# A change to a kernel

A Trainium2 kernel in raw Bass. Each change is traced through the code before it is run; then its result is given, and at the end why.

## The inputs

The reference program's inputs, by name, type and shape:

~~~text
x: float32 [16, 128, 128]
ctx_1024: float32 [16, 128, 128]
g_xattn: float32 [2]
g_ffn: float32 [2]
L0_xattn_w_q: float32 [128, 128]
L0_xattn_b_q: float32 [128]
L0_xattn_w_k: float32 [128, 128]
L0_xattn_b_k: float32 [128]
L0_xattn_w_v: float32 [128, 128]
L0_xattn_b_v: float32 [128]
L0_xattn_w_o: float32 [128, 128]
L0_xattn_b_o: float32 [128]
L0_ffn_gate_w: float32 [128, 64]
L0_ffn_shared_gate_w: float32 [128, 1]
L0_ffn_shared_gate_up_w: float32 [128, 512]
L0_ffn_shared_down_w: float32 [256, 128]
L0_ffn_expert_gate_up_w: float32 [64, 128, 128]
L0_ffn_expert_down_w: float32 [64, 64, 128]
L1_xattn_Wq: float32 [128, 128]
L1_xattn_bq: float32 [128]
L1_xattn_Wk: float32 [128, 128]
L1_xattn_bk: float32 [128]
L1_xattn_Wv: float32 [128, 128]
L1_xattn_bv: float32 [128]
L1_xattn_Wo: float32 [128, 128]
L1_xattn_bo: float32 [128]
L1_ffn_W: float32 [128, 128]
L1_ffn_b: float32 [128]
L1_ffn_V_r: float32 [128, 32]
L1_ffn_C: float32 [128, 32]
~~~

## The kernel

This version passes the check below. Parts that the changes do not touch are left out, as marked.

~~~python
from contextlib import ExitStack
import numpy as np
import concourse.bass as bass
from concourse import mybir
F32 = mybir.dt.float32
F16 = mybir.dt.float16
BF16 = mybir.dt.bfloat16
I32 = mybir.dt.int32
I16 = mybir.dt.int16
ALU = mybir.AluOpType
ACT = mybir.ActivationFunctionType
AXX = mybir.AxisListType.X
P = 128
NB = 16
D = 128
T = NB * P
HEADS, DH = 16, 8
G = 4
J = 4
SCALE = float(DH) ** -0.5
EXPERTS, TOPK, CAP = 64, 8, 64
FE = 64
FS = 256
SLOTS = EXPERTS * CAP
EG = 16
NG = EXPERTS // EG
DIG = 8
CH = NG * DIG
ROW = 256
EPS = 1e-5
C_ID, C_TRI, C_QUAD, C_OWN, C_DIG, C_TOK, C_TOK8 = 0, 128, 256, 260, 276, 284, 300
NCONST = 316
def shape_constants():
    c = np.zeros((P, NCONST), np.float32)
    p = np.arange(P)
    c[:, C_ID:C_ID + P] = np.eye(P)
    c[:, C_TRI:C_TRI + P] = p[:, None] < p[None, :]
    for j in range(J):
        c[:, C_QUAD + j] = p // 32 == j
    c[:, C_OWN:C_OWN + EG] = p[:, None] % EG == np.arange(EG)[None, :]
    c[:, C_DIG:C_DIG + DIG] = np.arange(DIG)
    c[:, C_TOK:C_TOK + NB] = p[:, None] + P * np.arange(NB)[None, :] + 1
    c[:, C_TOK8:C_TOK8 + NB] = TOPK * (p[:, None] + P * np.arange(NB)[None, :]) - TOPK * np.arange(NB)[None, :] - 1
    return c
def program(nc, x, ctx, consts, wqkvo, bcol, brow, gates, gate_w, sgu, sdown, egu, edown,
            ffn_wt, ffn_vt, ffn_ct, out):
    with ExitStack() as es:
        def sb(name, shape, dt=F32):
            return es.enter_context(nc.sbuf_tensor(name, shape, dt))
        def sem(name):
            return es.enter_context(nc.semaphore(name))
        bank = [es.enter_context(nc.psum_tensor(f"bank{i}", [P, 512], F32)) for i in range(8)]
        table = nc.dram_tensor("token_table", (T + 1, ROW), F32).ap()
        parts = nc.dram_tensor("expert_parts", (T * TOPK, D), F32).ap()
        X = sb("X", [P, NB, D])
        CON = sb("CON", [P, NCONST])
        W = sb("W", [P, 2, 4, D])
        BC = sb("BC", [P, 2, 3])
        NBO = 3 * D
        BIG = sb("BIG", [P, 8192])
        BR = BIG[:, 0:NBO]
# ... lines 62 to 64 left out
        GT = sb("GT", [P, 4])
        TH = sb("TH", [P, 4])
# ... lines 67 to 70 left out
        DIGS = sb("DIGS", [P, NG, DIG, EG], I16)
        ones_d = sb("ones_d", [P, G, 32])
        ident = CON[:, C_ID:C_ID + P]
        CXB = sb("CXB", [P, 2, D])
        XN = sb("XN", [P, 2, D])
        XC = sb("XC", [P, 2, 2 * D])
        HL = sb("HL", [P, 2, 2, P], F16)
        SEL = sb("SEL", [P, 2, 2, G, P], F16)
        QS = sb("QS", [P, 512], F16)
        STORE_A = sb("STORE_A", [P, 2048])
        STORE_B = sb("STORE_B", [P, 2048])
        QM = STORE_A[:, :].bitcast(F16).rearrange("p (b g j q) -> p b g j q", b=2, g=G, j=J)
        KS = sb("KS", [P, 2, G, P], F16)
        VM = sb("VM", [P, 2, G, D])
        VM_p = VM[:, :, :, :].rearrange("p b g d -> p b (g d)")
        VM_blocks = [bass.AP(v.tensor, v.offset, [v.ap[0], [32, J], [D + DH, G], [1, DH]]) for v in (VM_p[:, 0, :], VM_p[:, 1, :])]
        NM = sb("NM", [P, G, J], BF16)
        E = STORE_B[:, :].rearrange("p (g n) -> p g n", g=G)
        RD = sb("RD", [P, D])
        CN = sb("CN", [P, 2, D])
        STATS = sb("STATS", [P, 2, 6])
        MV = sb("MV", [P, NB, 2])
        MV_now = sb("MV_now", [P, 2])
        RS3 = sb("RS3", [P, NB, 1])
        RS = RS3[:, :, 0]
        VE = sb("VE", [P, NB])
        TB = sb("TB", [P, NB, ROW])
        XNT = sb("XNT", [P, T])
        GW = sb("GW", [P, EXPERTS + 1])
        SGU = sb("SGU", [P, 2 * FS])
        SD = sb("SD", [P, 2, D])
        EGU = sb("EGU", [P, EXPERTS, 2 * FE])
        ED = sb("ED", [P, EXPERTS // 2, D])
        ROUTE = sb("ROUTE", [P, 4, NB, EXPERTS])
        LG = ROUTE[:, 0, :, :]
        LM = sb("LM", [P, NB, EXPERTS])
        MASK = sb("MASK", [P, NB, EXPERTS], BF16)
        POS = ROUTE[:, 1, :, :]
        COUNT = ROUTE[:, 2, :, :]
        SLOT3 = ROUTE[:, 3, :, :].rearrange("p n e -> p (n e)").bitcast(I16).rearrange("p (w n e) -> p w n e", w=2, n=NB)
        SLOT, HI = SLOT3[:, 0, :, :], SLOT3[:, 1, :, :]
        LOW = sb("LOW", [P, NB, EXPERTS], I16)
        TOP = sb("TOP", [P, NB, 8])
        SUMS = sb("SUMS", [P, NB])
        SG = sb("SG", [P, NB])
        HOT = BIG[:, :].bitcast(F16).rearrange("p (w n g s e) -> p w n g s e", w=2, n=NB, g=NG, s=DIG)
        GA = BIG[:, :].rearrange("p (c r) -> p c r", r=ROW)
        IDX = sb("IDX", [P, NG, DIG, EG])
        IDF = sb("IDF", [P, CH])
        IDI = sb("IDI", [P, CH], I32)
        OWNP = sb("OWNP", [P, DIG, 2, EG])
        WD = sb("WD", [P, CH, 2])
        DST = sb("DST", [P, CH], I32)
        XG = STORE_A[:, :].rearrange("p (b s n) -> p b s n", b=2, s=DIG)
        TG = sb("TG", [P, 512])
        H1 = sb("H1", [P, 512])
        AH = sb("AH", [P, EG // 2, 2, CAP])
        YT = sb("YT", [P, DIG, DIG, EG // 2, 2])
        YS = ROUTE[:, :, :, :].rearrange("p a n e -> p (a n e)").rearrange("p (c d) -> p c d", d=D)
        TS_ = STORE_B[:, 0:1024].rearrange("p (c n) -> p c n", c=2)
        HS = STORE_B[:, 1024:2048].rearrange("p (c n) -> p c n", c=2)
        SH = sb("SH", [P, 4, D])
        PART = YS[:, 0:2 * TOPK, :].rearrange("p (b k) d -> p b (k d)", b=2)
        HALF = H1[:, :]
        QUARTER = TG[:, 0:256]
        YSUM = sb("YSUM", [P, 2, D])
        STATS_T = sb("STATS_T", [P, 2, 6])
        MV_T = sb("MV_T", [P, 2, 2])
        VAR_T = sb("VAR_T", [P, 2, 1])
        RS_T = sb("RS_T", [P, 2, 1])
        minus_half = sb("minus_half", [P, NB])
        FIRST = sb("FIRST", [1, 1])
        NTOP = sb("NTOP", [P, NB])
        TOPX = sb("TOPX", [P, NB, TOPK])
        ZERO = PART[:, 0, :]
        WF = sb("WF", [P, D])
        FWT = sb("FWT", [P, D])
        FVC = sb("FVC", [32, 2, D])
        zrow = sb("zrow", [1, ROW])
        OT = EGU[:, 0:8, :].rearrange("p (b n) d -> p b n d", b=2)
# ... lines 151 to 156 left out
        gates_done = sem("gates_done")
        max_mm, max_got, score_mm, exp_done, pv_mm = (sem(n) for n in ("max_mm", "max_got", "score_mm", "exp_done", "pv_mm"))
        xn_done, tr_mm, xc_done = sem("xn_done"), sem("tr_mm"), sem("xc_done")
        qk_mm, hi_done, split_done = sem("qk_mm"), sem("hi_done"), sem("split_done")
        qs_mm, q_stacked = sem("qs_mm"), sem("q_stacked")
        q_masked, q_masked3 = sem("q_masked"), sem("q_masked3")
        ks_mm, k_stacked = sem("ks_mm"), sem("k_stacked")
        v_mm, v_done = sem("v_mm"), sem("v_done")
        recip_done, ctx_done, o_mm, x_done, stat_done, mv_done = (
            sem(n) for n in ("recip_done", "ctx_done", "o_mm", "x_done", "stat_done", "mv_done"))
# ... lines 167 to 191 left out
        def wait(eng, semaphore, value):
            if isinstance(value, int) and value <= 0:
                return
            eng.wait_ge(semaphore, value)
        def over_batches(eng, layer, step, peeled=1):
            def pair(i, last):
                for p in range(2):
                    step(i, p, NB * layer + 2 * i + p, last)
            pair(0, False)
            with eng.Fori(1, NB // 2 - peeled) as i:
                pair(i, False)
            for i in range(NB // 2 - peeled, NB // 2):
                pair(i, i == NB // 2 - 1)
        block = es.enter_context(nc.Block())
        @block.sync
        def _(sp):
            sp.dma_start(X[:, 0:4, :], x_v[:, 0:4, :]).then_inc(ld_x[0], 16)
            sp.dma_start(CON[:, :], consts).then_inc(ld_con, 16)
            def ctx_tile(i, p, B, last):
                wait(sp, tr_mm, B - 1)
                b = i * 2 + p
                sp.dma_start(CXB[:, p, :], ctx_v[b, :, :]).then_inc(cx_in[p], 16)
# ... lines 214 to 222 left out
            def later_loads(b):
                ne, nk = EXPERTS // NB, EXPERTS // 2 // NB
                sp.dma_start(EGU[:, bass.ds(b * ne, ne), :], egu_v[b, :, :, :]).then_inc(ld_moe, 16)
                sp.dma_start(ED[:, bass.ds(b * nk, nk), :], edown_v[b, :, :, :]).then_inc(ld_moe, 16)
                sp.dma_start(parts_z[b, :, :], ZERO).then_inc(zero_st, 16)
# ... lines 228 to 242 left out
            def parts_tile(i, p, n):
                if isinstance(n, int):
                    wait(sp, p_first, n - 1)
                else:
                    wait(sp, p_step, 2 * n - 7)
                sp.dma_start(PART[:, p, :], parts_v[i * 2 + p, :, :]).then_inc(p_in[p], 16)
# ... lines 249 to 264 left out
            def rsqrt_of_variances(turn, lo, hi):
                pool.wait_ge(e_var, turn)
                pool.tensor_tensor(RS[:, lo:hi], VE[:, lo:hi], minus_half[:, lo:hi], ALU.pow).then_inc(e_rs, 1)
# ... lines 268 to 311 left out
            def tile_sum(i, p, n):
                pool.wait_ge(p_in[p], i * 16 + 16)
                wait(pool, p_sum, n - 2)
                pool.tensor_tensor(HALF[:, :], PART[:, p, 0:512], PART[:, p, 512:1024], ALU.add).then_inc(p_step, 1)
                pool.wait_ge(p_step, n * 2 - 3)
                pool.tensor_tensor(QUARTER[:, :], HALF[:, 0:256], HALF[:, 256:512], ALU.add).then_inc(p_step, 1)
                pool.wait_ge(p_step, n * 2 - 2)
                wait(pool, p_x, n - 1)
                pool.tensor_tensor(YSUM[:, p, :], QUARTER[:, 0:128], QUARTER[:, 128:256], ALU.add).then_inc(p_sum, 1)
            def tile_rsqrt(p, n):
                pool.wait_ge(p_var, n + 1)
                wait(pool, xn_done, n + (NB - 1))
                pool.tensor_tensor(RS_T[:, p, :], VAR_T[:, p, :], minus_half[:, 0:1], ALU.pow).then_inc(p_rs, 1)
# ... lines 325 to 336 left out
        def _(pe):
            def output_biases():
                pe.wait_ge(ld_w, 16)
                pe.wait_ge(ld_ffn, 48)
                for layer in range(2):
                    pe.matmul(bank[3][:, layer * D:(layer + 1) * D], BC[:, layer, 2:3].to_broadcast([P, P]),
                              W[:, layer, 3, :], start=True, stop=True)
                pe.matmul(bank[3][:, 2 * D:3 * D], FVC[:, 0, :], FVC[:, 1, :], start=True, stop=True).then_inc(bias_mm, 1)
            def transposes(layer, i, p, B, o=7):
                wait(pe, xn_done, B + 1)
                pe.wait_ge(cx_in[p], i * 16 + (NB // 2 * layer + 1) * 16)
                if o == 7:
                    wait(pe, split_done, B)
                    wait(pe, x_done, B - 3)
                pe.transpose(bank[o][:, 0:D], XN[:, p, :], ident)
                pe.transpose(bank[o][:, D:2 * D], CXB[:, p, :], ident).then_inc(tr_mm, 1)
            def v_project(layer, p, B, o=7):
                pe.matmul(bank[o][:, 0:D], XC[:, p, D:2 * D], W[:, layer, 2, :], start=True, stop=True).then_inc(v_mm, 1)
            def qk_project(layer, p, B, o=7):
                wait(pe, xc_done, B + 1)
                for which in range(2):
                    mm = pe.matmul(bank[o][:, (1 + which) * D:(2 + which) * D], W[:, layer, which, :],
                                   XC[:, p, which * D:(which + 1) * D], start=True, stop=True)
                mm.then_inc(qk_mm, 1)
            def stack(which, done, o=4):
                for g in range(G):
                    for part in range(2):
                        mm = pe.matmul(bank[o][:, g * P:(g + 1) * P], SEL[:, which, part, g, :], HL[:, which, part, :],
                                       start=(part == 0), stop=(part == 1))
                mm.then_inc(done, 1)
            def q_stack(B):
                wait(pe, split_done, B + 1)
                wait(pe, k_stacked, B)
                stack(0, qs_mm)
            def k_stack(B):
                wait(pe, q_stacked, B + 1)
                stack(1, ks_mm)
            def max_pass(p, g, B):
                if g == 0:
                    wait(pe, q_masked, B + 1)
                    wait(pe, q_masked3, B + 1)
                    wait(pe, k_stacked, B + 1)
                wait(pe, max_got, B * 4 + (g - 1))
                for j in range(J):
                    mm = pe.matmul(bank[g % 2][:, j * P:(j + 1) * P], QM[:, p, g, j, :], KS[:, p, g, :],
                                   start=True, stop=True)
                mm.then_inc(max_mm, 1)
            def scores(p, g, B):
                wait(pe, exp_done, B * 4 + (g - 1))
                t = bank[2 + g % 2]
                pe.matmul(t[:, :], KS[:, p, g, :], QM[:, p, g, :, :], start=True, stop=False)
                wait(pe, max_got, B * 4 + (g + 1))
                for j in range(J):
                    mm = pe.matmul(t[:, j * P:(j + 1) * P], NM[:, g, j:j + 1].to_broadcast([P, P]), negid_b[:, :],
                                   start=False, stop=(j == J - 1))
                mm.then_inc(score_mm, 1)
            def weighted(p, g, B):
                if g == 0:
                    wait(pe, ctx_done, B - 1)
                    wait(pe, v_done, B + 1)
                wait(pe, exp_done, B * 4 + (g + 1))
                acc = bank[5 + p]
                for j in range(J):
                    pe.matmul(acc[32 * j:32 * j + 32, 0:P], VM[:, p, g, 32 * j:32 * j + 32],
                              E[:, g, j * P:(j + 1) * P], start=(g == 0), stop=(g == G - 1), skip_group_check=True)
                for j in range(J):
                    mm = pe.matmul(acc[32 * j:32 * j + 32, P:2 * P], ones_d[:, g, :], E[:, g, j * P:(j + 1) * P],
                                   start=False, stop=(g == G - 1), skip_group_check=True)
                mm.then_inc(pv_mm, 1)
            def o_project(layer, p, B, read, value):
                wait(pe, ctx_done, B + 1)
                wait(pe, read, value)
                off = layer * D
                pe.matmul(bank[7][:, 0:D], CN[:, p, :], W[:, layer, 3, :], start=True, stop=False)
                pe.matmul(bank[7][:, 0:D], ones_b[:, :], B3[:, off:off + D], start=False, stop=True).then_inc(o_mm, 1)
            def transposed_tiles(layer, m):
                pe.wait_ge(e_xn, 4 * layer + m + 1)
                wait(pe, e_xt, 4 * layer + m)
                for n in range(4):
                    mm = pe.transpose(bank[4][:, n * P:(n + 1) * P], TB[:, 4 * m + n, 0:D], ident)
                mm.then_inc(e_tr, 1)
            def logits(m):
                pe.wait_ge(ld_shared, 48)
                pe.wait_ge(e_xt, m + 1)
                for n in range(4):
                    t = 4 * m + n
                    mm = pe.matmul(bank[m][:, n * 65:(n + 1) * 65], XNT[:, t * P:(t + 1) * P], GW[:, :],
                                   start=True, stop=True)
                mm.then_inc(m_lg, 1)
            def last_products(m):
                pe.wait_ge(e_xt, 4 + m + 1)
                for n in range(4):
                    t = 4 * m + n
                    pe.matmul(bank[m][:, n * P:(n + 1) * P], XNT[:, t * P:(t + 1) * P], WF[:, :],
                              start=True, stop=False)
                    mm = pe.matmul(bank[m][:, n * P:(n + 1) * P], ones_b[:, :], B3[:, 2 * D:NBO],
                                   start=False, stop=True)
                mm.then_inc(f_mm, 1)
            next_products = (logits, last_products)
            def attention(layer):
                B0 = NB * layer
                pe.wait_ge(ld_con, 16)
                transposes(layer, 0, 0, B0)
                if layer == 0:
                    pe.wait_ge(ld_w0, 32)
                else:
                    pe.wait_ge(ld_w, 16)
                qk_project(layer, 0, B0)
# ... lines 445 to 450 left out
                stack(1, ks_mm, 5)
                pe.wait_ge(v_done, B0 + 1)
                qk_project(layer, 1, B0 + 1, 6)
                if layer == 0:
# ... lines 455 to 461 left out
                def step(i, p, B, last):
                    q = 1 - p
                    end = last and p == 1
                    first = isinstance(i, int) and i == 0 and p == 0
                    for g in range(G):
                        if layer == 0 and first and g == 0:
                            pe.wait_ge(bias_set, 2)
                        if g < 2:
                            max_pass(p, g + 2, B)
                        elif not end:
                            max_pass(q, g - 2, B + 1)
                        if g < 3:
                            scores(p, g + 1, B)
                        elif not end:
                            scores(q, 0, B + 1)
                        if g == 3 and layer == 0 and isinstance(i, int) and B == 1:
                            pe.wait_ge(bias_set, 3)
                        if g == 3 and not first:
                            if not last:
                                o_project(layer, q, B - 1, split_done, B + 3)
                            elif p == 0:
                                o_project(layer, q, B - 1, v_done, B + 2)
                            else:
                                o_project(layer, q, B - 1, x_done, B - 1)
                        if g > 0:
                            weighted(p, g - 1, B)
                        elif not first:
                            weighted(q, G - 1, B - 1)
                        if g == 0 and not end:
                            k_stack(B + 1)
                        if g == 0 and not last:
                            transposes(layer, i + 1, p, B + 2)
                        if g == 1 and not last:
                            qk_project(layer, p, B + 2)
                        if g == 1 and not end:
                            if last:
                                wait(pe, x_done, B - 1)
                            v_project(layer, q, B + 1)
                        if g == 3 and not last:
                            q_stack(B + 2)
                        if end and g < 3:
                            if g == 0:
                                pe.wait_ge(k_stacked, B + 1)
                            transposed_tiles(layer, g)
                        if end and g > 1:
                            pe.wait_ge(max_got, 4 * B + g + 1)
                            next_products[layer](g - 2)
                over_batches(pe, layer, step)
                weighted(1, G - 1, B0 + NB - 1)
                o_project(layer, 1, B0 + NB - 1, x_done, B0 + NB - 1)
                pe.wait_ge(exp_done, 4 * (B0 + NB))
                next_products[layer](2)
            attention(0)
            def shared_up(m, c):
                for w in range(2):
                    pe.matmul(bank[4 * c + w][:, :], SGU[:, (2 * w + c) * P:(2 * w + c + 1) * P],
                              XNT[:, m * 512:(m + 1) * 512], start=True, stop=True).then_inc(h_mm, 1)
            def shared_down(m):
                pe.wait_ge(h_act, 2 * m + 2)
                for n in range(4):
                    for c in range(2):
                        mm = pe.matmul(bank[4][:, n * P:(n + 1) * P], HS[:, c, n * P:(n + 1) * P], SD[:, c, :],
                                       start=(c == 0), stop=(c == 1))
                mm.then_inc(h_dn, 1)
            pe.wait_ge(m_mask, 2)
            chosen = MASK[:, 0:8, :]
            pe.wait_ge(ctx_done, NB)
            pe.matmul(bank[6][:, :], tri_b[:, :], chosen, start=True, stop=False)
            for t in range(7):
                pe.matmul(bank[6][:, (t + 1) * 64:512], ones_b[:, :], MASK[:, t:t + 1, :].to_broadcast([P, 7 - t, 64]),
                          start=False, stop=False)
            pe.matmul(bank[6][:, :], off_b[:, :], chosen, start=False, stop=True).then_inc(m_pos, 1)
            transposed_tiles(0, 3)
            pe.wait_ge(x_done, NB)
            for t in range(8):
                pe.matmul(bank[7][:, :], ones_b[:, :], MASK[:, t:t + 1, :].to_broadcast([P, 8, 64]),
                          start=(t == 0), stop=False)
            logits(3)
            def token_numbers(t):
                pe.wait_ge(m_hot, t + 1)
                for g in range(NG):
                    mm = pe.matmul(bank[5][:, g * P:(g + 1) * P], HOT[:, 0, t, g, :, :],
                                   HOT[:, 1, t, g, :, :], start=(t == 0 and g == 0),
                                   stop=(t == NB - 1), skip_group_check=True)
                return mm
# ... lines 547 to 558 left out
            def expert_in(g):
                pe.wait_ge(g_in[g], 16 * DIG)
                for h in range(2):
                    if g == 1:
                        pe.wait_ge(g_xt, h + 1)
                    elif g > 1:
                        pe.wait_ge(g_ys, 2 * (g - 2) + h + 1)
                    for s in range(4):
                        mm = pe.transpose(bank[6 + h][:, s * P:(s + 1) * P], GA[:, g * DIG + 4 * h + s, 0:D], ident)
                    mm.then_inc(g_tr, 1)
            def expert_up(g):
                pe.wait_ge(g_xt, 2 * g + 2)
                wait(pe, g_act, g)
                for k in range(EG // 2):
                    for w in range(2):
                        for u in range(2):
                            e = 2 * k + u
                            mm = pe.matmul(bank[2 + w][64 * u:64 * u + 64, k * CAP:(k + 1) * CAP],
                                           EGU[:, EG * g + e, w * FE:(w + 1) * FE],
                                           XG[:, g % 2, :, :].rearrange("p s (a e) -> p s a e", e=EG)[:, :, :, e],
                                           start=True, stop=True)
                mm.then_inc(g_up, 1)
            def expert_down(g):
                pe.wait_ge(g_act, g + 1)
                wait(pe, g_yt, g)
                for k in range(EG // 2):
                    mm = pe.matmul(bank[k // 4][:, k % 4 * P:(k % 4 + 1) * P], ED[:, g * (EG // 2) + k, :],
                                   AH[:, k, :, :], start=True, stop=True)
                mm.then_inc(g_dn, 1)
            def expert_back(g):
                pe.wait_ge(g_yt, g + 1)
                pe.wait_ge(g_xt, (4, 6, 8, 8)[g])
                for h in range(2):
                    if g == 3:
                        pe.wait_ge(g_ys, 4 + h + 1)
                    for s in range(4):
                        mm = pe.transpose(bank[6 + h][:, s * P:(s + 1) * P],
                                          YT[:, 4 * h + s, :, :, :].rearrange("p a k u -> p (a k u)"), ident)
                    mm.then_inc(g_bk, 1)
# ... lines 598 to 633 left out
            pe.wait_ge(h_sh, 3)
            shared_up(3, 1)
            shared_down(3)
            pe.wait_ge(g_xt, 2 * NG)
            pe.wait_ge(g_ys, 2 * NG)
            attention(1)
            transposed_tiles(1, 3)
            last_products(3)
        @block.scalar
        def _(act):
            act.dma_start(W[:, 0, :, :], wqkvo[:, 0, :, :]).then_inc(ld_w0, 16)
            act.dma_start(BC[:, :, :], bcol).then_inc(ld_w0, 16)
            act.wait_ge(const_set, 1)
            act.activation(FIRST[:, :], ones_b[0:1, 0:1], ACT.Tanh)
            act.dma_start(W[:, 1, :, :], wqkvo[:, 1, :, :]).then_inc(ld_w, 16)
            act.dma_start(GT[:, :], gates.rearrange("(a n) -> a n", a=1).to_broadcast([P, 4])).then_inc(ld_b, 16)
            act.dma_start(BR[:, :], brow.rearrange("(a n) -> a n", a=1).to_broadcast([P, NBO])).then_inc(ld_b, 16)
            act.dma_start(FWT[:, :], ffn_wt).then_inc(ld_ffn, 16)
            act.dma_start(FVC[:, 0, :], ffn_vt).then_inc(ld_ffn, 16)
            act.dma_start(FVC[:, 1, :], ffn_ct).then_inc(ld_ffn, 16)
            def transposed(p, B, o=7):
                wait(act, tr_mm, B + 1)
                wait(act, v_mm, B - 1)
                act.activation(XC[:, p, :], bank[o][:, 0:2 * D], ACT.Copy).then_inc(xc_done, 1)
            def values(p, B, o=7):
                wait(act, v_mm, B + 1)
                wait(act, pv_mm, B * 4 - 4)
                act.activation(VM_blocks[p], bank[o][:, 0:D].rearrange("p (j g d) -> p j g d", j=J, g=G),
                               ACT.Copy).then_inc(v_done, 1)
            def high_parts(layer, B, o=7):
                wait(act, qk_mm, B + 1)
                wait(act, ks_mm, B)
                act.activation(HL[:, 0, 0, :], bank[o][:, D:2 * D], ACT.Identity, bias=BC[:, layer, 0:1])
                act.activation(HL[:, 1, 0, :], bank[o][:, 2 * D:3 * D], ACT.Identity,
                               bias=BC[:, layer, 1:2]).then_inc(hi_done, 1)
            def q_stack_out(B):
                wait(act, qs_mm, B + 1)
                wait(act, q_masked, B)
                wait(act, q_masked3, B)
                act.activation(QS[:, :], bank[4][:, :], ACT.Copy).then_inc(q_stacked, 1)
            def q_mask3(p, B):
                wait(act, q_stacked, B + 1)
                wait(act, score_mm, B * 4 - 4)
                act.activation(QM[:, p, :, J - 1, :], QS[:, :].rearrange("p (g q) -> p g q", g=G), ACT.Copy,
                               scale=CON[:, C_QUAD + J - 1:C_QUAD + J]).then_inc(q_masked3, 1)
            def k_stack_out(p, B, o=4):
                wait(act, ks_mm, B + 1)
                wait(act, score_mm, B * 4 - 4)
                act.activation(KS[:, p, :, :].rearrange("p g k -> p (g k)"), bank[o][:, :],
                               ACT.Copy).then_inc(k_stacked, 1)
            def exponentials(g, B):
                wait(act, score_mm, B * 4 + (g + 1))
                wait(act, pv_mm, B * 4 + (g - 3))
                act.activation(E[:, g, :], bank[2 + g % 2][:, :], ACT.Exp, scale=SCALE).then_inc(exp_done, 1)
            def transposed_tiles(layer, m):
                act.wait_ge(e_tr, 4 * layer + m + 1)
                act.activation(XNT[:, m * 512:(m + 1) * 512], bank[4][:, :], ACT.Copy).then_inc(e_xt, 1)
            def logits(m):
                act.wait_ge(zero_st, 16 * (NB + 1))
                act.wait_ge(m_lg, m + 1)
                v = bank[m][:, 0:260].rearrange("p (n e) -> p n e", n=4)
                act.activation(SG[:, 4 * m:4 * m + 4], v[:, :, EXPERTS], ACT.Copy)
                act.activation(LG[:, 4 * m:4 * m + 4, :], v[:, :, 0:EXPERTS], ACT.Copy).then_inc(m_lgc, 1)
            def attention(layer):
                B0 = NB * layer
                transposed(0, B0)
                if layer == 0:
                    act.wait_ge(vm_zero, 1)
                    act.wait_ge(ld_w0, 32)
                high_parts(layer, B0)
                values(0, B0, 6)
                transposed(1, B0 + 1, 5)
                q_stack_out(B0)
                k_stack_out(0, B0, 5)
                q_mask3(0, B0)
                high_parts(layer, B0 + 1, 6)
                if layer == 0:
                    act.wait_ge(ld_b, 32)
                    act.activation(TH[:, :], GT[:, :], ACT.Tanh).then_inc(gates_done, 1)
                exponentials(0, B0)
                def step(i, p, B, last):
                    end = last and p == 1
                    q = 1 - p
                    for g in range(G):
                        if g == 0 and not end:
                            q_stack_out(B + 1)
                        if g == 1 and not end:
                            q_mask3(q, B + 1)
                        if g < 3:
                            exponentials(g + 1, B)
                        elif not end:
                            exponentials(0, B + 1)
                        if g == 0 and not end:
                            k_stack_out(q, B + 1)
                        if g == 0 and not last:
                            transposed(p, B + 2)
                        if g == 1 and not end:
                            values(q, B + 1)
                        if g == 1 and not last:
                            high_parts(layer, B + 2)
                        if end and g < 3:
                            transposed_tiles(layer, g)
                        if end and g > 1 and layer == 0:
                            logits(g - 2)
                over_batches(act, layer, step)
            attention(0)
            def logit_exponentials(m):
                act.wait_ge(m_top, m + 1)
                for t in range(4 * m, 4 * m + 4):
                    ins = act.activation(LM[:, t, :], LG[:, t, :], ACT.Exp, bias=NTOP[:, t:t + 1])
                ins.then_inc(m_exp, 1)
            logits(2)
            transposed_tiles(0, 3)
            for m in range(2):
                logit_exponentials(m)
            logits(3)
            act.wait_ge(m_lgc, 4)
            act.activation(SG[:, :], SG[:, :], ACT.Tanh, scale=0.5).then_inc(m_less, 1)
            for t in range(NB):
                if t == 8:
                    for m in (2, 3):
                        logit_exponentials(m)
                    act.wait_ge(m_less, 2)
                    act.activation(TOPX[:, :, :], TOPX[:, :, :], ACT.Exp).then_inc(m_less, 1)
                act.wait_ge(m_raw, t + 1)
                act.activation(HOT[:, 1, t, :, :, :], HOT[:, 1, t, :, :, :], ACT.Copy,
                               scale=CON[:, C_TOK + t:C_TOK + t + 1]).then_inc(m_hot, 1)
            def shared_tanh(m, c):
                act.wait_ge(h_mm, 4 * m + 2 * c + 1)
                wait(act, h_h1, 2 * (m - 1) + c + 1)
                act.activation(TS_[:, c, :], bank[4 * c][:, :], ACT.Tanh, scale=0.5).then_inc(h_tanh, 1)
            def expert_in(g):
                for h in range(2):
                    act.wait_ge(g_tr, 2 * g + h + 1)
                    wait(act, g_up, g - 1)
                    act.activation(XG[:, g % 2, 4 * h:4 * h + 4, :],
                                   bank[6 + h][:, :].rearrange("p (s n) -> p s n", s=4), ACT.Copy).then_inc(g_xt, 1)
            def expert_tanh(g):
                act.wait_ge(g_up, g + 1)
                wait(act, g_h1, g)
                act.activation(TG[:, :], bank[2][:, :], ACT.Tanh, scale=0.5).then_inc(g_tanh, 1)
            def expert_out(g):
                act.wait_ge(g_dn, g + 1)
                wait(act, g_bk, 2 * g)
                for b in range(2):
                    ins = act.activation(YT[:, :, :, :, :].rearrange("p s a k u -> p (s a) k u")[:, :, 4 * b:4 * b + 4, :],
                                         bank[b][:, :].rearrange("p (k u n) -> p n k u", k=4, u=2), ACT.Copy)
                ins.then_inc(g_yt, 1)
# ... lines 782 to 802 left out
        def _(dve):
            def variances(lo, hi):
                dve.tensor_scalar(VE[:, lo:hi], MV[:, lo:hi, 1], EPS, None, ALU.add).then_inc(e_var, 1)
            def normalised(layer, i, p, B):
                wait(dve, tr_mm, B - 1)
                b = i * 2 + p
                if layer == 0:
                    mean, scale = MV[:, b, 0:1], RS3[:, b, :]
                else:
                    dve.wait_ge(p_rs, B + (2 - NB))
                    mean, scale = MV_T[:, p, 0:1], RS_T[:, p, :]
                dve.tensor_scalar(XN[:, p, :], X[:, b, :], mean, scale, ALU.subtract, ALU.mult).then_inc(xn_done, 1)
            def tile_add(i, p, n):
                wait(dve, p_sum, n - 1)
                b = i * 2 + p
                dve.scalar_tensor_tensor(out=X[:, b, :], in0=YSUM[:, p, :], scalar=1.0, in1=X[:, b, :],
                                         op0=ALU.mult, op1=ALU.add).then_inc(p_x, 1)
            def before_tile_statistics(n):
                dve.wait_ge(p_x, n + 1)
                wait(dve, p_aggr, n - 1)
            def tile_statistics(i, p, n):
                dve.bn_stats(STATS_T[:, p, :], X[:, i * 2 + p, :]).then_inc(p_stat, 1)
            def before_tile_variance(n):
                dve.wait_ge(p_stat, n + 1)
            def tile_variance(p, n):
                dve.bn_aggr(MV_T[:, p, :], STATS_T[:, p, :]).then_inc(p_aggr, 1)
            def tile_variance_out(p, n):
                dve.wait_ge(p_aggr, n + 1)
                dve.tensor_scalar(VAR_T[:, p, :], MV_T[:, p, 1:2], EPS, None, ALU.add).then_inc(p_var, 1)
            def input_statistics(lo, hi):
                for n in range(lo, hi + 1):
                    if n < hi:
                        if n >= 2:
                            dve.wait_ge(mv_done, n - 1)
                        dve.bn_stats(STATS[:, n % 2, :], X[:, n, :]).then_inc(stat_done, 1)
                    if n > lo:
                        dve.wait_ge(stat_done, n)
                        dve.bn_aggr(MV[:, n - 1, :], STATS[:, (n - 1) % 2, :]).then_inc(mv_done, 1)
# ... lines 841 to 861 left out
            def output_biases():
                dve.wait_ge(bias_mm, 1)
                dve.wait_ge(ld_b, 32)
                dve.tensor_tensor(WF[:, :], bank[3][:, 2 * D:3 * D], FWT[:, :], ALU.add).then_inc(bias_set, 1)
                dve.tensor_tensor(BR[:, 0:2 * D], bank[3][:, 0:2 * D], BR[:, 0:2 * D], ALU.add).then_inc(bias_set, 1)
            def bias_high_part():
                dve.wait_ge(bias_set, 2)
                dve.tensor_copy(BR_part[:, 0, :], BR[:, :]).then_inc(dve_set, 1)
                dve.wait_ge(dve_set, 3)
                dve.tensor_tensor(BR_rest[:, :], BR[:, :], BR_part[:, 0, :], ALU.subtract).then_inc(dve_set, 1)
            def bias_middle_part():
                dve.wait_ge(dve_set, 4)
                dve.tensor_copy(BR_part[:, 1, :], BR_rest[:, :]).then_inc(dve_set, 1)
            def bias_low_part():
                dve.wait_ge(dve_set, 5)
                dve.tensor_tensor(BR[:, :], BR_rest[:, :], BR_part[:, 1, :], ALU.subtract).then_inc(dve_set, 1)
            def bias_rows():
                dve.wait_ge(const_set, 9)
                dve.tensor_copy(B3[0:1, 0:NBO], BR_part[0:1, 0, :])
                dve.tensor_copy(B3[32:33, 0:NBO], BR_part[32:33, 1, :])
                dve.wait_ge(dve_set, 6)
                dve.tensor_copy(B3[64:65, 0:NBO], BR[64:65, :]).then_inc(bias_set, 1)
            def maxima(g, B):
                wait(dve, max_mm, B * 4 + (g + 1))
                wait(dve, score_mm, B * 4 + (g - 3))
                dve.tensor_reduce(NM[:, g, :], bank[g % 2][:, :].rearrange("p (j k) -> p j k", j=J), AXX,
                                  ALU.max).then_inc(max_got, 1)
            def low_parts(layer, B, o=7):
                wait(dve, hi_done, B + 1)
                for which in range(2):
                    ins = dve.scalar_tensor_tensor(out=HL[:, which, 1, :], in0=bank[o][:, (1 + which) * D:(2 + which) * D],
                                                   scalar=BC[:, layer, which:which + 1], in1=HL[:, which, 0, :],
                                                   op0=ALU.add, op1=ALU.subtract)
                ins.then_inc(split_done, 1)
            def q_mask(p, B):
                wait(dve, q_stacked, B + 1)
                wait(dve, score_mm, B * 4 - 4)
                for j in range(J - 1):
                    ins = dve.tensor_scalar(QM[:, p, :, j, :], QS[:, :].rearrange("p (g q) -> p g q", g=G),
                                            CON[:, C_QUAD + j:C_QUAD + j + 1], None, ALU.mult)
                ins.then_inc(q_masked, 1)
            def reciprocals(p, B):
                wait(dve, pv_mm, B * 4 + 4)
                wait(dve, ctx_done, B)
                dve.reciprocal(RD[:, :], bank[5 + p][:, D:2 * D]).then_inc(recip_done, 1)
            def normalise_context(p, B):
                wait(dve, recip_done, B + 1)
                dve.tensor_tensor(CN[:, p, :], bank[5 + p][:, 0:D], RD[:, :], ALU.mult).then_inc(ctx_done, 1)
            def residual(layer, i, p, B):
                wait(dve, o_mm, B + 1)
                b = i * 2 + p
                dve.scalar_tensor_tensor(out=X[:, b, :], in0=bank[7][:, 0:D], scalar=TH[:, layer:layer + 1],
                                         in1=X[:, b, :], op0=ALU.mult, op1=ALU.add).then_inc(x_done, 1)
            def before_statistics(layer, B):
                wait(dve, x_done, B + 1)
            def before_mean_variance(layer, B):
                wait(dve, stat_done, B + (NB + 1))
                wait(dve, mv_done, B + NB)
            def statistics(layer, i, p, B):
                dve.bn_stats(STATS[:, p, :], X[:, i * 2 + p, :]).then_inc(stat_done, 1)
            def mean_variance(layer, i, p, B):
                dve.bn_aggr(MV_now[:, :], STATS[:, p, :]).then_inc(aggr_done, 1)
            def keep_mean_variance(layer, i, p, B):
                wait(dve, aggr_done, B + 1)
                dve.tensor_copy(MV[:, i * 2 + p, :], MV_now[:, :]).then_inc(mv_done, 1)
            routing_steps = [0]
            def link(ins):
                routing_steps[0] += 1
                ins.then_inc(m_step, 1)
                dve.wait_ge(m_step, routing_steps[0])
            def next_tiles(layer, m):
                dve.wait_ge(e_rs, 2 * layer + m // 3 + 3)
                for t in range(4 * m, 4 * m + 4):
                    ins = dve.tensor_scalar(TB[:, t, 0:D], X[:, t, :], MV[:, t, 0:1], RS[:, t:t + 1],
                                            ALU.subtract, ALU.mult)
                ins.then_inc(e_xn, 1)
            def best(m):
                c = slice(4 * m, 4 * m + 4)
                dve.wait_ge(m_lgc, m + 1)
                for t in range(4 * m, 4 * m + 4):
                    ins = dve.max(TOP[:, t, :], LG[:, t, :])
                link(ins)
                for t in range(4 * m, 4 * m + 4):
                    ins = dve.match_replace(POS[:, t, :], TOP[:, t, :], LG[:, t, :], -3.0e38)
                dve.tensor_scalar(NTOP[:, c], TOP[:, c, 0], -1.0, None, ALU.mult).then_inc(m_top, 1)
                dve.wait_ge(m_top, m + 1)
                dve.tensor_tensor(MASK[:, c, :], POS[:, c, :], LG[:, c, :], ALU.not_equal).then_inc(m_mask, 1)
            def last_out(m):
                dve.wait_ge(f_mm, m + 1)
                if m >= 2:
                    dve.wait_ge(f_st[m % 2], 16)
                dve.scalar_tensor_tensor(out=OT[:, m % 2, :, :].rearrange("p n d -> p (n d)"), in0=bank[m][:, :],
                                         scalar=TH[:, 3:4], in1=X[:, 4 * m:4 * m + 4, :].rearrange("p n d -> p (n d)"),
                                         op0=ALU.mult, op1=ALU.add).then_inc(f_x, 1)
            next_work = (best, last_out)
            def attention(layer):
                B0 = NB * layer
                def first_sum(n):
                    dve.wait_ge(p_in[n], 16)
                    dve.tensor_reduce(YSUM[:, n, :], PART[:, n, :].rearrange("p (k d) -> p d k", k=TOPK), AXX,
                                      ALU.add).then_inc(p_first, 1)
                    dve.wait_ge(p_first, n + 1)
                def first_tile(n):
                    tile_add(n // 2, n % 2, n)
                    before_tile_statistics(n)
                    tile_statistics(n // 2, n % 2, n)
                    before_tile_variance(n)
                    wait(dve, xn_done, n + (NB - 1))
                    tile_variance(n % 2, n)
                    tile_variance_out(n % 2, n)
# ... lines 972 to 989 left out
                def step(i, p, B, last):
                    q = 1 - p
                    end = last and p == 1
                    first = isinstance(i, int) and i == 0
                    one_back = i - 1 if p == 0 else i
                    alone = first and p == 0
                    arriving = layer == 1 and not last and not (isinstance(i, int) and B + 3 >= 2 * NB)
                    ni, n = i + 1 + p, B + (3 - NB)
                    for g in range(G):
                        if g == 2 and arriving and alone:
                            before_tile_statistics(n)
                        if g == 3 and arriving:
                            before_tile_variance(n)
                        if g == 0 and not last and (layer == 0 or p == 0):
                            normalised(layer, i + 1, p, B + 2)
                        if g < 2:
                            maxima(g + 2, B)
                        elif not end:
                            maxima(g - 2, B + 1)
                        if g == 0:
                            if not last and layer == 1 and p == 1:
                                normalised(layer, i + 1, p, B + 2)
                            if not first:
                                before_statistics(layer, B - 2)
                            if not end:
                                q_mask(q, B + 1)
                            if not first:
# ... lines 1017 to 1019 left out
                                before_mean_variance(layer, B - 2)
                            if arriving:
                                tile_add(ni, q, n)
                            if not alone:
                                reciprocals(q, B - 1)
                            if not first:
                                mean_variance(layer, i - 1, p, B - 2)
                            if not alone:
                                normalise_context(q, B - 1)
                            if not first:
                                keep_mean_variance(layer, i - 1, p, B - 2)
                        if g == 2:
                            if not last:
                                low_parts(layer, B + 2)
                            if arriving:
                                tile_statistics(ni, q, n)
                        if g == 3:
                            if arriving:
                                tile_variance(q, n)
                            if not alone:
                                residual(layer, one_back, q, B - 1)
                            if arriving:
                                tile_variance_out(q, n)
                        if last and p == 0 and g == 0:
                            dve.wait_ge(mv_done, NB * (layer + 1) + 12)
                            variances(0, 12)
                        if last and p == 0 and g >= 2:
                            next_tiles(layer, g - 2)
                        if end and g == 0:
                            next_tiles(layer, 2)
                        if end and g == 3:
                            next_work[layer](0)
                        if layer == 0 and alone:
                            if g < 3:
                                dve.wait_ge(ld_x[g + 1], 16)
                                input_statistics(4 * g + 4, 4 * g + 8)
                            else:
                                bias_middle_part()
                        elif layer == 0 and first:
                            if g == 0:
                                dve.wait_ge(mv_done, NB)
                                variances(4, NB)
                                bias_low_part()
                            elif g == 1:
                                bias_rows()
                            elif g == 3:
                                dve.wait_ge(e_rs, 2)
                over_batches(dve, layer, step, peeled=layer + 1)
                n = NB // 2 - 1
                B1 = B0 + NB - 1
                reciprocals(1, B1)
                normalise_context(1, B1)
                for p in range(2):
                    if p == 1:
                        residual(layer, n, p, B1 - 1 + p)
                    before_statistics(layer, B1 - 1 + p)
                    statistics(layer, n, p, B1 - 1 + p)
                    before_mean_variance(layer, B1 - 1 + p)
                    mean_variance(layer, n, p, B1 - 1 + p)
                    keep_mean_variance(layer, n, p, B1 - 1 + p)
                dve.wait_ge(mv_done, NB * (layer + 2))
                variances(12, NB)
                next_work[layer](1)
                next_tiles(layer, 3)
            attention(0)
            best(2)
            flat = "p n e -> p (n e)"
            def slots(h):
                c = slice(8 * h, 8 * h + 8)
                dve.wait_ge(m_pos, h + 1)
                dve.tensor_scalar(SLOT[:, c, :].rearrange(flat), bank[6 + h][:, :], float(CAP), None,
                                  ALU.add).then_inc(m_slot, 1)
                dve.wait_ge(m_slot, h + 1)
                dve.tensor_scalar(LOW[:, c, :], SLOT[:, c, :], DIG - 1, None, ALU.bitwise_and)
                link(dve.tensor_scalar(HI[:, c, :], SLOT[:, c, :], 3, None, ALU.logical_shift_right))
            def one_hots(t):
                for w, digit in ((0, HI), (1, LOW)):
                    of_tile = digit[:, t, :].rearrange("p (g o e) -> p g o e", g=NG, o=1)
                    ins = dve.tensor_tensor(HOT[:, w, t, :, :, :], of_tile.to_broadcast([P, NG, DIG, EG]),
                                            DIGS[:, :, :, :], ALU.is_equal)
                ins.then_inc(m_raw, 1)
            slots(0)
            for t in range(4):
                one_hots(t)
            best(3)
            for t in range(4, 8):
                one_hots(t)
            dve.wait_ge(m_mask, 4)
            dve.tensor_tensor_scan(COUNT[:, :, :].rearrange(flat), MASK[:, :, :].rearrange(flat),
                                   MASK[:, :, :].rearrange(flat), 0.0, ALU.add, ALU.bypass).then_inc(m_scan, 1)
            dve.wait_ge(m_less, 1)
# ... lines 1111 to 1127 left out
            def shared_hidden(m, c):
                dve.wait_ge(h_tanh, 2 * m + c + 1)
                dve.wait_ge(h_mm, 4 * m + 2 * c + 2)
                wait(dve, h_dn, m)
                dve.scalar_tensor_tensor(out=HS[:, c, :], in0=TS_[:, c, :], scalar=1.0, in1=bank[4 * c][:, :],
                                         op0=ALU.add, op1=ALU.mult).then_inc(h_h1, 1)
                dve.wait_ge(h_h1, 2 * m + c + 1)
                dve.tensor_tensor(HS[:, c, :], HS[:, c, :], bank[4 * c + 1][:, :], ALU.mult).then_inc(h_act, 1)
            def shared_out(m):
                dve.wait_ge(h_dn, m + 1)
                wait(dve, h_x, m)
                dve.tensor_tensor(SH[:, :, :], bank[4][:, :].rearrange("p (n d) -> p n d", n=4),
                                  SG[:, 4 * m:4 * m + 4].rearrange("p (n o) -> p n o", o=1).to_broadcast([P, 4, D]),
                                  ALU.mult).then_inc(h_sh, 1)
                dve.wait_ge(h_sh, m + 1)
                dve.scalar_tensor_tensor(out=X[:, 4 * m:4 * m + 4, :], in0=SH[:, :, :], scalar=TH[:, 2:3],
                                         in1=X[:, 4 * m:4 * m + 4, :], op0=ALU.mult, op1=ALU.add).then_inc(h_x, 1)
            def slot_data(g):
                dve.wait_ge(g_in[g], 16 * DIG)
                mine = GA[:, g * DIG:(g + 1) * DIG, D:ROW].rearrange("p s (w e) -> p s w e", w=2)[:, :, :, EG * g:EG * g + EG]
                link(dve.tensor_tensor(OWNP[:, :, :, :], mine,
                                       own.rearrange("p (o u e) -> p o u e", o=1, u=1).to_broadcast([P, DIG, 2, EG]), ALU.mult))
                link(dve.tensor_reduce(WD[:, g * DIG:(g + 1) * DIG, :], OWNP[:, :, :, :], AXX, ALU.add))
                dve.tensor_copy(DST[:, g * DIG:(g + 1) * DIG], WD[:, g * DIG:(g + 1) * DIG, 1]).then_inc(g_wd, 1)
            def expert_hidden(g):
                dve.wait_ge(g_tanh, g + 1)
                dve.scalar_tensor_tensor(out=H1[:, :], in0=TG[:, :], scalar=1.0, in1=bank[2][:, :],
                                         op0=ALU.add, op1=ALU.mult).then_inc(g_h1, 1)
                dve.wait_ge(g_h1, g + 1)
                wait(dve, g_dn, g)
                for u in range(2):
                    r = slice(64 * u, 64 * u + 64)
                    ins = dve.tensor_tensor(AH[r, :, u, :], H1[r, :].rearrange("p (k n) -> p k n", k=EG // 2),
                                            bank[3][r, :].rearrange("p (k n) -> p k n", k=EG // 2), ALU.mult)
                ins.then_inc(g_act, 1)
            def weighted_outputs(g):
                for h in range(2):
                    dve.wait_ge(g_bk, 2 * g + h + 1)
                    c = g * DIG + 4 * h
                    dve.tensor_tensor(YS[:, c:c + 4, :], bank[6 + h][:, :].rearrange("p (s d) -> p s d", s=4),
                                      WD[:, c:c + 4, 0:1].to_broadcast([P, 4, D]), ALU.mult).then_inc(g_ys, 1)
# ... lines 1169 to 1194 left out
def kernel(x, ctx_1024, g_xattn, g_ffn, L0_xattn_w_q, L0_xattn_b_q, L0_xattn_w_k, L0_xattn_b_k, L0_xattn_w_v,
# ... lines 1196 to 1225 left out
    for name, v in data.items():
        v = np.ascontiguousarray(v)
        arrays[f"in_{name}"] = v
        aps[name] = nc.dram_tensor(f"in_{name}", v.shape, mybir.dt.from_np(v.dtype), kind="ExternalInput").ap()
    out = nc.dram_tensor("out_0", (T, D), F32, kind="ExternalOutput").ap()
# ... lines 1231 to 1234 left out
~~~

## The check

Each version is built for the chip and then run in the instruction-level simulator with its race detector on. The run must end, and the outputs must be finite and agree with the reference within bounds. A version can fail by a data race, a semaphore race, a deadlock, NaN or inf, wrong values, a read of memory that it has not written, or a refusal by the build. The simulator fills memory that was never written with NaN and refuses most reads of bytes that still belong to an earlier tile.

## Change 1, to the kernel above

~~~diff
--- before.py
+++ after.py
@@ -406,6 +406,7 @@
             def o_project(layer, p, B, read, value):
                 wait(pe, ctx_done, B + 1)
                 wait(pe, read, value)
+                wait(pe, v_done, B + 3 if read is split_done else B + 2)
                 off = layer * D
                 pe.matmul(bank[7][:, 0:D], CN[:, p, :], W[:, layer, 3, :], start=True, stop=False)
                 pe.matmul(bank[7][:, 0:D], ones_b[:, :], B3[:, off:off + D], start=False, stop=True).then_inc(o_mm, 1)
@@ -661,6 +662,7 @@
                 act.activation(VM_blocks[p], bank[o][:, 0:D].rearrange("p (j g d) -> p j g d", j=J, g=G),
                                ACT.Copy).then_inc(v_done, 1)
             def high_parts(layer, B, o=7):
+                wait(act, v_mm, B)
                 wait(act, qk_mm, B + 1)
                 wait(act, ks_mm, B)
                 act.activation(HL[:, 0, 0, :], bank[o][:, D:2 * D], ACT.Identity, bias=BC[:, layer, 0:1])
@@ -727,10 +729,10 @@
                             k_stack_out(q, B + 1)
                         if g == 0 and not last:
                             transposed(p, B + 2)
+                        if g == 1 and not last:
+                            high_parts(layer, B + 2)
                         if g == 1 and not end:
                             values(q, B + 1)
-                        if g == 1 and not last:
-                            high_parts(layer, B + 2)
                         if end and g < 3:
                             transposed_tiles(layer, g)
                         if end and g > 1 and layer == 0:
~~~

### Trace

1. The hunks, in order.
 - `o_project` (PE) gains `wait(pe, v_done, B + 3 if read is split_done else B + 2)` ahead of its write of `bank[7][:, 0:D]`.
 - `high_parts` (ACT) gains `wait(act, v_mm, B)` ahead of its reads of `bank[o]` columns D to 3D, which write `HL`.
 - The ACT `step` at `g == 1` now runs `high_parts(layer, B + 2)` before `values(q, B + 1)`. Both use bank 7.

2. Can the new `v_mm` wait be met? From `step` the call is `high_parts(layer, B + 2)`, so it asks `v_mm >= B + 2`. PE at `g == 1` issues `qk_project(layer, p, B + 2)` and then `v_project(layer, q, B + 1)`, whose increment is number B + 2. At B = 0 that is 2, at B = 7 it is 9, at B = 13 it is 15. Nothing between the two PE calls needs `hi_done` or `split_done` of batch B + 2. In the prologue, `high_parts(layer, B0)` asks 0 in layer 0 (skipped) and 16 in layer 1, already reached. `high_parts(layer, B0 + 1, 6)` asks B0 + 1, which `values(0, B0, 6)` earlier in the same queue has already required. The wait can be met.

3. What does that wait protect? `v_project` writes bank 7 columns 0 to D while `high_parts` reads other columns of that bank. The Trainium skill's PSUM page says bank and quadrant decide a collision, not columns. The old order got this from `wait(act, v_mm, B + 1)` in `values`; the new line restores the PE-against-ACT order.

4. Is DVE still ordered against `values`? `low_parts(layer, B + 2)` waits `hi_done >= B + 3`, raised by `high_parts`. Formerly `values` stood ahead of that increment on ACT. Now `values` may read columns 0 to D while DVE reads D to 3D of the same bank. The PSUM page counts reads by two engines in one bank and quadrant as a collision too. Before `low_parts`, DVE runs `maxima(0, B + 1)`, whose `max_mm` does not depend on this `values`. So overlap is possible but depends on timing: ACT goes straight on to `values`, while DVE has a reduction first. No bytes conflict, since both sides read.

5. Does `o_project` still come after `values` has read bank 7? `split_done` no longer implies that, hence the new wait. Called as `o_project(layer, q, B - 1, split_done, B + 3)`, it asks `v_done >= B + 2`. `values(q, B + 1)` gives exactly increment B + 2: at B = 1 it asks 3, given by `values(0, 2)`; at B = 8 it asks 10. `values` needs `pv_mm >= 4B`, from `weighted(q, G - 1, B - 1)`, issued by PE at `g == 0`. Met.

6. The other callers, layer 0, take the `else` branch.
 - B = 14, `last`, p = 0: parameter 13, read `v_done`; the new wait asks 15, weaker than its own 16. Met by `values(1, 15)`.
 - B = 15, p = 1: parameter 14, read `x_done`; the wait asks 16. `values(1, 15)`, run in step 14, supplies the sixteenth. Met.
 - After `over_batches`: `o_project(layer, 1, B0 + NB - 1, x_done, B0 + NB - 1)` has parameter 15, so the wait asks 17.

7. Can `v_done` reach 17 there? The increments come from `values`: one in the prologue (`values(0, B0, 6)`) plus one per step with `not end`, B = 0 to 14, which is fifteen. The total is 16. The seventeenth is `values(0, 16, 6)` in ACT's `attention(1)`, and it needs `v_mm >= 17`. PE issues `v_project` number 17 only in its own `attention(1)`, behind this wait in the same queue. ACT also stops sooner: after `attention(0)`, `logits(2)` needs `m_lg >= 3`, which PE's `next_products[layer](2)` supplies, also behind the wait. The ACT `attention` and `step` bodies are printed whole. The cycle is closed.

8. Left-out lines in PE's `attention` prologue cannot help, being ahead of the final call; the count of `v_done` rests on the printed ACT lines. DVE then waits too: `residual` of batch 15 needs `o_mm >= 16`.

9. Ranking. The unordered bank 7 reads of step 4 come earlier but depend on overlap, and involve reads only. The wait for 17 against a ceiling of 16 occurs on every schedule at the end of layer 0. The forecast is a hang, with a bank conflict as the lesser possibility.

Verdict before the run: it deadlocks (chance of passing: 3 in 100).

### Result

The version failed with a data race.

~~~text
PsumBankConflict: PSUM bank conflict (core 0): DVE READ(bank7) and the earlier Activation READ(bank7) both use PSUM bank 7, partitions 0-31, and nothing orders them: the earlier instruction is Activation instruction #30 and engine DVE is only synchronized with Activation instructions through #29.
Prior Instruction I-2793 : ACT Activation wait:S[v_mm]>=2 out=[dt.float32@VM_set+512:[[1024, 128], [32, 4], [136, 4], [1, 8]]] in=[dt.float32@bank7_set:[[512, 128], [1, 128]], 0, 1, 0] func=ActivationFunctionType.Copy  update:S[v_done]++1
Current Instruction I-3504 : DVE TensorScalarPtr wait:S[hi_done]>=3 out=[dt.float16@HL_set+128:[[512, 128], [1, 128]]] in=[dt.float32@bank7_set+128:[[512, 128], [1, 128]], dt.float32@BC_set:[[6, 128], [1, 1]], dt.float16@HL_set:[[512, 128], [1, 128]]] op0=AluOpType.add reverse0=False op1=AluOpType.subtract reverse1=False apply_transpose=False is_tensor_scalar_addr=False is_scalar_tensor_tensor=True is_tensor_tensor_scan=False negate_second_output=False 
~~~

## Trying a fix

Step 4 found this: I-2793 is `values(1, 1)`, I-3504 `low_parts` of batch 2, whose `hi_done` 3 no longer covers it. DVE must wait `v_done` at the batch number. Step 7's unreachable 17 also needs mending: 16 suffices, already reached.

~~~diff
--- before.py
+++ after.py
@@ -407,5 +407,5 @@
                 wait(pe, ctx_done, B + 1)
                 wait(pe, read, value)
-                wait(pe, v_done, B + 3 if read is split_done else B + 2)
+                wait(pe, v_done, B + 3 if read is split_done else B + 1)
                 off = layer * D
                 pe.matmul(bank[7][:, 0:D], CN[:, p, :], W[:, layer, 3, :], start=True, stop=False)
@@ -891,4 +891,5 @@
             def low_parts(layer, B, o=7):
                 wait(dve, hi_done, B + 1)
+                wait(dve, v_done, B)
                 for which in range(2):
                     ins = dve.scalar_tensor_tensor(out=HL[:, which, 1, :], in0=bank[o][:, (1 + which) * D:(2 + which) * D],
~~~

For batch 2 `low_parts` now asks `v_done >= 2`, the increment of I-2793, so the two reads are ordered. PE issues that `v_project` before the `max_pass` DVE has already awaited, so no cycle forms. The final `o_project` asks 16, within the ceiling. Its earlier calls remain covered, since the step 14 call waits for 16 itself. The remaining risk is another ordering lost by the swap, or a `low_parts` call in left-out lines; both look unlikely. Chance of passing: 90 in 100.

The patched version passed the check.

The pass confirms that the version is clean with both edits, in the simulator and not on a chip; neither was run alone. "DVE must wait `v_done`" is too strong: `values` back ahead of `high_parts` would also order the reads, but would take back that hunk. The `low_parts` wait cures the conflict; with it `low_parts` again starts only after both `values` and `high_parts`, as before the change. With it, the `o_project` wait is redundant in every printed call.

## Why change 1 failed

The check asks whether two engines' accesses to one PSUM bank and quadrant are ordered; columns, and both being reads, do not matter. Before the change `values` stood ahead of `high_parts` in ScalarE's strict FIFO, so `hi_done` covered both. On a chip too, the Trainium skill's PSUM page says, such reads at once raise `PSUM_COLLISION` and mostly return wrong data; whether they overlap there was not run.

The trace in hindsight. Step 4 found the very pair, then said "So overlap is possible but depends on timing", and step 9 wrongly ranked it below the hang. The check needs no overlap in the run, and step 4 had already shown that no wait orders the pair. The pair arises from B = 0, g = 2, whereas the `v_done` >= 17 wait stands after `over_batches`; position should have decided the ranking.

Step 4's "No bytes conflict, since both sides read" was true but no comfort, given the collision rule quoted beside it.

Step 7's count is right: one prologue `values` plus fifteen in the steps gives 16, against 17 asked, with the next increment behind PE's own wait. That hang was not run, as the conflict stopped the version first. The patched version asks `B + 1` there, which is 16, a count that `weighted` of batch 15 has already awaited on PE.

To carry over. When two accesses by one engine to one PSUM bank and quadrant are swapped, check which of them the semaphore awaited by another engine that uses them now covers; an unordered pair found there, reads included, should be ranked by its place in the program and not by how likely the overlap seems.
